# A change to a kernel

A Trainium2 kernel in raw Bass. Each change is traced through the code before it is run; then its result is given, and at the end why.

## The inputs

From the reference program:

~~~python
kernel_name = 'mk_hybrid_d1_jaxref_r8_fc9cd8'
~~~

The reference program's inputs, by name, type and shape:

~~~text
L0_attn_a_x: float32 [1, 1024, 256]
L0_attn_a_wq: float32 [2048, 256]
L0_attn_a_wk: float32 [512, 256]
L0_attn_a_wv: float32 [512, 256]
L0_attn_a_wo: float32 [256, 2048]
L0_attn_b_in_proj_w: float32 [1156, 256]
L0_attn_b_conv_w: float32 [640, 4]
L0_attn_b_conv_b: float32 [640]
L0_attn_b_dt_bias: float32 [4]
L0_attn_b_A_log: float32 [4]
L0_attn_b_D: float32 [4]
L0_attn_b_norm_w: float32 [512]
L0_attn_b_out_proj_w: float32 [256, 512]
L0_ffn_gate_w: float32 [8, 256]
L0_ffn_w_up: float32 [704, 256]
L0_ffn_w_gate: float32 [704, 256]
L0_ffn_w_down: float32 [256, 704]
L0_ffn_up_A: float32 [8, 16, 256]
L0_ffn_up_B: float32 [8, 704, 16]
L0_ffn_gate_A: float32 [8, 16, 256]
L0_ffn_gate_B: float32 [8, 704, 16]
L0_ffn_down_A: float32 [8, 16, 704]
L0_ffn_down_B: float32 [8, 256, 16]
~~~

## The kernel

This version passes the check below. Parts that the changes do not touch are left out, as marked.

~~~python
from contextlib import ExitStack
import numpy as np
import concourse.bass as bass
from concourse import mybir
F32 = mybir.dt.float32
F32R = mybir.dt.float32r
BF16 = mybir.dt.bfloat16
U16 = mybir.dt.uint16
U32 = mybir.dt.uint32
ALU = mybir.AluOpType
ACT = mybir.ActivationFunctionType
AX = mybir.AxisListType
P = 128
T = 1024
NT = T // P
D = 256
KB = D // P
HALF = T // 2
HT = NT // 2
HI, LO = 0, 1
TERMS = ((HI, HI), (HI, LO), (LO, HI))
LN_EPS = 1e-5
MASKED = -1e30
HEADS, KV, HD = 16, 4, 128
GROUP = HEADS // KV
SINK, WINDOW = 4, 32
QB, NB_Q = 30, 3
QT_LEN = QB * NB_Q
KB_WIN = QB + WINDOW
# ... lines 30 to 34 left out
NKEY = SINK + KWIN
# ... lines 36 to 41 left out
EXPERTS, RANK, HID = 8, 16, 704
# ... lines 43 to 45 left out
ALPHA = 2.0
SLOTS = 2
INNER, NH, STATE, CONV = 512, 4, 64, 4
CB = 6
INP_COLS = INNER + INNER + 2 * P
C_ID, C_AFTER, C_UPTO, C_ONES = (P * i for i in range(4))
B_ID, B_ECOL, B_M0 = 0, P, 2 * P
# ... lines 53 to 59 stand in the diff
FB_UP, FB_GT, FB_UPB, FB_GTB = 0, KB * P, 2 * KB * P, 2 * KB * P + P
FB_DN = FB_GTB + P
FB_DA = FB_DN + D
FB = FB_DA + ER
F_DB = F_BLK + HB * FB
# ... lines 65 to 69 left out
def build(nc, ins, out, phases=4):
    ctx = ExitStack()
    with ctx:
# ... lines 73 to 80 left out
        def at(name, shape, dt, offset):
            return nc.alloc_sbuf_tensor_at(name, shape, dt, offset=offset)
        cf_all = keep("const_f32", [P, 4 * P], F32)
        cf = cf_all[:, :]
        gw_hl = keep("router_w_hl", [P, GW_PAD], F32R)
        cb_bits = keep("const_bf16_bits", [P, B_END], U16)
        cb = cb_bits[:, :].bitcast(BF16)
        par = keep("params", [P, PR_END], F32)
# ... lines 89 to 102 left out
        A_W = A_PR + -(-(3 * NB_Q * KBLK * 4) // 32) * 32 + 1056
        A_Q = A_W + 32768
# ... lines 105 to 111 left out
        identb = cb[:, B_ID:B_ID + P]
        ones = cf[:, C_ONES:C_ONES + P]
        PS = ctx.enter_context(nc.psum_tensor("psum", [P, 8, 512], F32))
        def bank(i):
            return PS[:, i, :]
        xT = at("xT_hl", [P, 2, KB, T], F32R, A_X)
        xn_in_xT = at("xn", [P, 2, KB, T], F32, A_X)
        def f32(ap):
            return ap.bitcast(F32)
# ... lines 121 to 125 left out
        def spread(ap, n):
            return ap.rearrange("p (a o) -> p a o", o=1).broadcast_to([ap.shape[0], ap.shape[1], n])
        def repeat(ap, n):
            return ap.rearrange("p (o a) -> p o a", o=1).broadcast_to([ap.shape[0], n, ap.shape[1]])
        s_x = [sem("x_half0"), sem("x_half1")]
        s_cf, s_cb, s_par, s_out = sem("const_f32_in"), sem("const_bf16_in"), sem("params_in"), sem("out_stored")
        s_init, s_gwh, s_gwl = sem("init"), sem("router_w_hi"), sem("router_w_lo")
# ... lines 133 to 193 left out
        def attention():
# ... lines 195 to 198 left out
            raw = at("w_raw", [P, 4, 1024], F32, A_W + 16384)
# ... lines 200 to 231 left out
            def part(n, which):
# ... lines 233 to 267 left out
            def sync(e):
                for n, name in enumerate(loads):
                    if n >= 4:
                        e.wait_ge(s_wl, n - 3)
                    src = {"wk": ins["wk"], "wv": ins["wv"]}.get(name)
                    if src is None:
                        src = ins[name[:2]][int(name[2])]
# ... lines 275 to 292 left out
            def gather(e, copy, which, k):
                src = xT[:, which, k, :]
# ... lines 295 to 297 left out
            def pe(e):
# ... lines 299 to 314 left out
                def queries(n):
                    g, h = n // (2 * GROUP), n % GROUP
                    half = n // GROUP % 2
# ... lines 318 to 413 left out
            def act(e):
# ... lines 415 to 422 left out
                def q_evac(n):
                    h, half, g = n % GROUP, n // GROUP % 2, n // (2 * GROUP)
# ... lines 425 to 429 left out
                    e.activation(qT[:, HALF * half:HALF * half + HALF, h], bank(6), ACT.Copy,
                                 scale=float(HD) ** -0.5).then_inc(s_qt, 1)
                def exps(u):
# ... lines 433 to 435 left out
                    rows, parts, p = probs(u)
# ... lines 437 to 442 left out
                for j in range(NJ):
                    if j in FIRST_UNITS:
                        exps(FIRST_UNITS[j])
                    e.wait_ge(s_v, j + 1)
                    e.activation(v_hl[0:NK[j], HI, j, :], bank(4 + j % 2)[0:NK[j], :], ACT.Copy).then_inc(s_vhi, 1)
                    if j < GROUP:
                        q_evac(j)
# ... lines 450 to 456 stand in the diff
                    if u >= 2:
                        e.wait_ge(s_o, u - 1)
                    e.activation(pT_hl[0:nk, u % 2, HI, 0:n], bank(2 + u % 2)[0:nk, 0:n], ACT.Copy).then_inc(s_phi, 1)
                def oT_hi(u):
# ... lines 461 to 466 left out
                    e.activation(out_view(oT_hl[:, HI], j), out_psum(u, j), ACT.Copy).then_inc(s_ohi, 1)
# ... lines 468 to 480 left out
            def dve(e):
# ... lines 482 to 496 left out
                def recip(u):
                    rows, parts, p = probs(u)
# ... lines 499 to 505 left out
                def row_max(u):
                    g, j = units[u]
                    rows, parts, masked = probs(u)
# ... lines 509 to 516 left out
                    e.tensor_tensor(masked, bank(u % 2)[0:rows, 0:n].rearrange("p (n k) -> p n k", n=parts),
                                    (cb[0:rows, B_M0:B_M1] if j == 0 else cb[0:rows, B_M1:B_END])
                                    .rearrange("p (n k) -> p n k", n=parts), ALU.add).then_inc(s_mask, 1)
# ... lines 520 to 522 left out
                    e.tensor_reduce(NEGM[0:rows, u % 4, 0:parts], masked, AX.X, ALU.max, negate=True).then_inc(s_max, 1)
                for j in range(NJ):
                    if j in FIRST_UNITS:
                        row_max(FIRST_UNITS[j])
                    e.wait_ge(s_vhi, j + 1)
                    e.tensor_tensor(v_hl[0:NK[j], LO, j, :], bank(4 + j % 2)[0:NK[j], :],
                                    f32(v_hl[0:NK[j], HI, j, :]), ALU.subtract).then_inc(s_vlo, 1)
# ... lines 530 to 536 stand in the diff
                    e.wait_ge(s_phi, u + 1)
                    e.tensor_tensor(pT_hl[0:nk, u % 2, LO, 0:n], bank(2 + u % 2)[0:nk, 0:n],
                                    f32(pT_hl[0:nk, u % 2, HI, 0:n]), ALU.subtract).then_inc(s_plo, 1)
                def oT_lo(u):
                    g, j = units[u]
                    e.wait_ge(s_ohi, u + 1)
                    e.tensor_tensor(out_view(oT_hl[:, LO], j), out_psum(u, j), f32(out_view(oT_hl[:, HI], j)),
                                    ALU.subtract).then_inc(s_olo, 1)
                def add(n):
# ... lines 546 to 548 left out
                    e.tensor_tensor(x[:, n % NT, :], bank(7)[:, 0:D], x[:, n % NT, :], ALU.add).then_inc(s_add, 1)
# ... lines 550 to 566 left out
            def pool(e):
                def gather_keys(w):
# ... lines 569 to 572 left out
                    k0 = kT[:, g, Q0[j] - WINDOW:T]
# ... lines 574 to 576 left out
                def normalise(u):
                    rows, parts, p = probs(u)
# ... lines 579 to 586 left out
                    wide = bass.AP(z.tensor, z.offset + SINK, [z.ap[0], (NKEY + QB, NB_Q), (1, KB_WIN)])
# ... lines 588 to 628 left out
        F_EVENTS = dict(lg=2, lgt=2, lgr=2, lgc=2, m8=NT, ix=NT, ixf=2, hot=4, mt=1, mtT=1, gm=1, dg=1, nm=1, nmc=1, ex=SLOTS, sum=1,
                        rs=1, wt=1, wb=4, wbc=4, u=4, uhi=4, ulo=4, mk=4, mk0=2, mk1=4, um_dve=4, um_pool=12,
                        da=2, dd0=4, dd=2, dh=2, dl=2, y=2, add=4)
        F_EVENTS |= {n: 2 * HB for n in "a b d sil0 sil1 t0 t1 ch0 ch1 mix mxh mxl".split()} | dict(chh=4 * HB, chl=4 * HB)
        FS = {n: sem(f"ffn_{n}") for n in F_EVENTS}
        def ffn(tag, first, before):
# ... lines 635 to 683 left out
            def half(h):
                return slice(HALF * h, HALF * h + HALF)
# ... lines 686 to 852 left out
            def act(e):
# ... lines 854 to 857 left out
                def a_hi(h, parts=(0, 1)):
                    for which in parts:
                        need(e, "u", 2 * h + which + 1)
                        e.activation(us_hl[:, h, which, HI, :], bank(4 + which), ACT.Copy,
                                     scale=ALPHA).then_inc(FS["uhi"], 1)
# ... lines 863 to 879 left out
                def silu(i, s):
                    need(e, "ab"[s], i + 1)
                    if i >= 1:
                        need(e, f"t{s}", i)
                    e.activation(sil[:, s, :], bank(i % 2), ACT.Silu).then_inc(FS[f"sil{s}"], 1)
# ... lines 885 to 923 left out
            def dve(e):
# ... lines 925 to 976 left out
                e.tensor_tensor(WT, EX, spread(RS, NT), ALU.mult).then_inc(FS["wt"], 1)
# ... lines 978 to 1012 left out
                def add(h):
# ... lines 1014 to 1088 left out
        def mixer(before):
            GAP = A_V + 2 * F_END * 4
# ... lines 1091 to 1098 left out
            sd = at("ssd_small", [P, 13 * 32], F32, GAP + 4096)
            assert GAP + 4096 + 13 * 128 <= A_W
            zs = at("silu_z", [P, NH, T], F32, A_W + 8192)
            dt_in = at("dt_in", [P, T], F32, A_W + 24576)
            cb_pre = at("conv_cb", [P, T], F32, A_W + 28672)
            xs = at("xs", [P, NH, T], F32, A_Q + 32768)
            xsD = at("xs_D", [P, NH, T], F32, A_Q + 49152)
            bcT = at("bcT", [P, 2, T], F32, A_Q + 65536)
# ... lines 1107 to 1120 stand in the diff
            g_hi = at("g_hi", [P, NH, P], F32R, slots.pop(0))[:, :, :]
# ... lines 1122 to 1153 stand in the diff
                else:
                    e.wait_ge(S["ipz"], others.index(n) + 1)
            def piece(n):
                return slice(M_CUTS[n], M_CUTS[n + 1])
            def w_part(b, which, k):
# ... lines 1159 to 1162 left out
            W_ORDER = ("0", "out", "z", "c")
            def w_hi0(e):
                e.wait_ge(S["raw"], 16 * 4)
                e.activation(w0[HI], m_raw[:, piece(0)], ACT.Copy).then_inc(S["wh"], 1)
            def w_lo0(e):
                e.wait_ge(S["wh"], W_ORDER.index("0") + 1)
                e.tensor_tensor(w0[LO], m_raw[:, piece(0)], f32(w0[HI]), ALU.subtract).then_inc(S["wl"], 1)
            def w_hi_out(e):
                for h in range(NH):
                    o = M_OUT + h * D
                    m = e.activation(w_out[HI][:, h * D:(h + 1) * D], m_raw[:, o:o + D], ACT.Copy,
                                     scale=par[:, PR_NW + h:PR_NW + h + 1])
                m.then_inc(S["wh"], 1)
            def w_lo_out(e):
                e.wait_ge(S["wh"], W_ORDER.index("out") + 1)
# ... lines 1178 to 1195 left out
            def in_proj(e, n):
                b, h = order[n]
                e.wait_ge(S["wl"], W_ORDER.index("0" if b < 2 else "c" if b < CB else "z") + 1)
                former = [m for m in range(n) if IN_BANK[m] == IN_BANK[n]]
                if former:
                    bank_taken(e, former[-1])
                for k in range(KB):
                    m = three(e, bank(IN_BANK[n]), lambda w: w_part(b, w, k), lambda w: xT[:, w, k, half(h)],
                              k == 0, k == KB - 1)
                m.then_inc(S["ip"], 1)
# ... lines 1206 to 1213 left out
            def half(h):
                return slice(HALF * h, HALF * h + HALF)
            def tile(c):
                return slice(P * c, P * c + P)
            def sync(e):
                before["um0_done"](e)
                for n in range(4):
                    e.dma_start(m_raw[:, piece(n)], ins["ssd"][:, piece(n)]).then_inc(S["raw"], 16)
            def pe(e):
                for n in range(4, 7):
                    in_proj(e, n)
                before["free"](e)
                in_proj(e, 7)
                ln["tr"](e, 1)
# ... lines 1228 to 1264 stand in the diff
                    if c:
                        e.wait_ge(S["X"], c)
                    for h in range(NH):
# ... lines 1268 to 1280 stand in the diff
                        e.wait_ge(S["st"], c)
                        e.wait_ge(S["y"], c)
                    e.wait_ge(S["X"], c + 1)
                    for h in range(NH):
                        m = e.matmul(bank(4)[:, tile(h)], xd[c % 2][:, h, :], wt[c % 2][:, h, :], start=h == 0,
                                     stop=c == 0 and h == NH - 1, skip_group_check=True)
                    if c:
                        for h in range(NH):
                            m = e.matmul(bank(4)[:, tile(h)], st[c % 2][:, h, :], ce[c % 2][:, h, :], start=False,
                                         stop=h == NH - 1, skip_group_check=True)
                    m.then_inc(S["Y"], 1)
                    if c < NT - 1:
                        e.wait_ge(S["xdd"], c + 1)
                        e.wait_ge(S["bt"], c + 1)
                        e.matmul(bank(5), btok[:, c % 2, :], xdd[c % 2].rearrange("p h l -> p (h l)"),
                                 start=True, stop=True).then_inc(S["St"], 1)
                def project(c):
                    if c == 0:
# ... lines 1299 to 1308 stand in the diff
                        m = three(e, bank(6 + c % 2)[:, 0:D], lambda w: (g_hi, g_lo)[w][:, h, :],
                                  lambda w: w_out[w][:, h * D:(h + 1) * D], h == 0, h == NH - 1)
                    m.then_inc(S["O"], 1)
                for i in range(NT + 3):
                    if i < NT:
# ... lines 1314 to 1322 left out
            def act(e):
                def last_tap(n):
                    b, h = order[n]
                    e.wait_ge(S["ip"], n + 1)
                    if n == 0:
                        before["tt_done"](e)
                    if h == 0:
                        e.activation(halo[:, b, :], bank(IN_BANK[n])[:, HALF - TAPS:HALF], ACT.Copy)
                    tap = PR_CW + CONV * b + CONV - 1
                    e.activation(dst(b)[:, half(h)], bank(IN_BANK[n]), ACT.Identity, scale=par[:, tap:tap + 1],
                                 bias=par[:, PR_CB + b:PR_CB + b + 1]).then_inc(S["tap"], 1)
# ... lines 1334 to 1337 left out
                def silu_z(n):
                    b, h = order[n]
                    e.wait_ge(S["ip"], n + 1)
                    e.activation(zs[:, b - CB, half(h)], bank(IN_BANK[n]), ACT.Silu).then_inc(S["ipz"], 1)
                def silu(i):
                    b, h = order[convs[i]]
                    e.wait_ge(S["cv"], cv_count(i + 1))
                    if h:
                        e.wait_ge(S["join"], CONVS.index(b) + 1)
                    if b == 0:
                        e.wait_ge(S["bcz"], 1)
                        for n, rows in enumerate((slice(STATE, P), slice(0, STATE))):
                            m = e.activation(bcT[0:STATE, n, half(h)], cb_pre[rows, half(h)], ACT.Silu)
                        m.then_inc(S["sl"], 1)
                        return
                    e.activation(dst(b)[:, half(h)], dst(b)[:, half(h)], ACT.Silu).then_inc(S["sl"], 1)
                last_tap(0)
                dt_copy(1)
                for n in range(2, 6):
                    silu_z(n)
                last_tap(6)
                last_tap(7)
                ln["hi"](e, 1)
                silu(0)
# ... lines 1362 to 1390 stand in the diff
                        e.wait_ge(S["de"], c + 1)
# ... lines 1392 to 1402 stand in the diff
                        e.activation(btok[:, c % 2, :], bank(2)[:, P:2 * P], ACT.Copy).then_inc(S["bt"], 1)
                        e.wait_ge(S["xt"], c + 1)
                        if c >= 2:
                            e.wait_ge(S["Y"], c - 1)
                        if c == 0:
                            e.wait_ge(S["dt_pool"], DT_DONE)
                        for h in range(NH):
                            m = e.activation(xd[c % 2][:, h, :], bank(3)[:, tile(h)], ACT.Copy,
                                             scale=DT[:, c * NH + h:c * NH + h + 1])
                        m.then_inc(S["X"], 1)
                    if 2 <= i <= NT - 1:
                        c = i - 1
# ... lines 1415 to 1425 stand in the diff
                        c = i - 2
                        e.wait_ge(S["g"], c + 1)
                        if c:
                            e.wait_ge(S["O"], c)
                        e.activation(g_hi, gy[c % 2], ACT.Copy).then_inc(S["ghi"], 1)
                        if c >= 2:
                            e.wait_ge(S["ss"], c - 1)
                        e.activation(g2[c % 2], gy[c % 2], ACT.Square).then_inc(S["g2"], 1)
                early(phase, "hi0", e)
# ... lines 1435 to 1480 stand in the diff
                        e.wait_ge(S["O"], c + 1)
                        e.tensor_scalar(VE[:, c:c + 1], bank(6 + c % 2)[:, D:D + 1], 1.0 / INNER, 1e-5, ALU.mult,
# ... lines 1483 to 1501 stand in the diff
                        e.tensor_tensor(g_lo, gy[c % 2], f32(g_hi), ALU.subtract).then_inc(S["glo"], 1)
                    if 1 <= i <= NT:
                        c = i - 1
                        new = st[(c + 1) % 2]
                        if c < NT - 1:
                            e.wait_ge(S["St"], c + 1)
                            add = bank(5).rearrange("p (h l) -> p h l", h=NH)
                            if c:
                                e.wait_ge(S["st1"], c)
                                e.wait_ge(S["Y"], c)
                                e.tensor_tensor(new, add, st_t, ALU.add).then_inc(S["st"], 1)
                            else:
                                e.tensor_copy(new, add).then_inc(S["st"], 1)
                        e.wait_ge(S["Y"], c + 1)
                        if c >= 2:
                            e.wait_ge(S["glo"], c - 1)
                            e.wait_ge(S["g2"], c - 1)
                        e.wait_ge(S["xd"], (NH - 1) * (1 if c < HT else 2))
                        e.wait_ge(S["xda"], 1 if c < HT else 2)
                        e.tensor_tensor(gy[c % 2], bank(4).rearrange("p (h l) -> p h l", h=NH), xsD[:, :, tile(c)],
                                        ALU.add).then_inc(S["y"], 1)
                    if i == NT + 3:
                        early(phase, "logits_copy0", e)
                    if i >= 4:
                        c = i - 4
                        e.wait_ge(S["ri"], c + 1)
                        e.scalar_tensor_tensor(out=x[:, c, :], in0=bank(6 + c % 2)[:, 0:D], scalar=RI[:, c:c + 1],
                                               in1=x[:, c, :], op0=ALU.mult, op1=ALU.add).then_inc(S["fin"], 1)
# ... lines 1530 to 1536 left out
            t3 = lambda a: a.rearrange("p (t h) -> p t h", h=NH)
            def pool(e):
                before["free"](e)
                e.memset(bcT[:, :, :], 0.0).then_inc(S["bcz"], 1)
                ln["rstd"](e, 1)
                for i, b in enumerate(CONVS):
                    e.wait_ge(S["tap"], i + 1)
                    tap = lambda k: par[:, PR_CW + CONV * b + k:PR_CW + CONV * b + k + 1]
                    e.tensor_scalar(carry[:, b, :], halo[:, b, :], tap(0), None, ALU.mult)
                    e.tensor_scalar(parts[:, b, 0:2], halo[:, b, 1:3], tap(1), None, ALU.mult)
                    e.tensor_scalar(parts[:, b, 2:3], halo[:, b, 2:3], tap(2), None, ALU.mult).then_inc(S["part"], 1)
                    e.wait_ge(S["part"], 2 * i + 1)
# ... lines 1549 to 1562 stand in the diff
                    e.wait_ge(S["sl"], i + 1)
                    e.tensor_scalar(xsD[:, n, half(h)], xs[:, n, half(h)], par[:, PR_D + n:PR_D + n + 1], None,
                                    ALU.mult).then_inc(S["xd"], 1)
                done = [0]
                def step(i):
                    i.then_inc(S["dt_pool"], 1)
                    done[0] += 1
                    e.wait_ge(S["dt_pool"], done[0])
                def join(i):
                    b, h = order[convs[NC // 2 + i]]
                    out = dst(b)[:, HALF:HALF + TAPS]
                    e.wait_ge(S["cv"], cv_count(NC // 2 + i + 1))
                    e.wait_ge(S["carry"], i + 1)
                    e.tensor_tensor(out, out, carry[:, b, :], ALU.add).then_inc(S["join"], 1)
                e.wait_ge(S["dt_dve"], 2)
                step(e.tensor_scalar(RL, V, 0.0, None, ALU.max))
                e.wait_ge(S["dt_act"], 2)
                step(e.tensor_scalar(U1, E1, 1.0, None, ALU.add))
                step(e.tensor_scalar(D1, U1, -1.0, None, ALU.add))
                step(e.tensor_scalar(Z1, D1, 0.0, None, ALU.is_equal))
                step(e.tensor_tensor(N1, D1, Z1, ALU.add))
                step(e.tensor_scalar(AN, AN, -1.0, None, ALU.mult))
                e.wait_ge(S["dt_dve"], 3)
                step(e.tensor_tensor(SP, R1, E1, ALU.mult))
                e.wait_ge(S["dt_act"], 3)
# ... lines 1588 to 1602 stand in the diff
                    if i >= 4:
# ... lines 1604 to 1615 stand in the diff
                                        ALU.mult).then_inc(S["xdd"], 1)
                    if c < NH - 1:
                        make_xd(NC // 2 + 1 + c)
                    if 1 <= i <= NT:
# ... lines 1620 to 1630 stand in the diff
            phase.update(w_hi0=w_hi0, w_lo0=w_lo0, w_hi_out=w_hi_out, w_lo_out=w_lo_out, w_hi_in=w_hi_in,
                         w_lo_z=w_lo_z, w_lo_conv=w_lo_conv, in_proj0=in_proj0, in_proj_z0=in_proj_z0)
            phase.update(sync=sync, pe=pe, act=act, dve=dve, pool=pool, spare=5, banks_free=banks_free,
                         banks_free2=banks_free2, us_free=lambda e: e.wait_ge(S["y"], NT),
                         x_ready=lambda e, t: e.wait_ge(S["fin"], t + 1),
                         xt_free=lambda e, h: e.wait_ge(S["ip"], 2 * NB),
# ... lines 1637 to 1650 left out
        def _(e):
            for h in range(2):
                rows = ins["x"][HALF * h:HALF * h + HALF, :].rearrange("(t p) d -> p t d", p=P)
                e.dma_start(x[:, HT * h:HT * h + HT, :], rows).then_inc(s_x[h], 16)
# ... lines 1655 to 1659 left out
            for t in range(0, NT, 2):
                last["x_ready"](e, t + 1)
                rows = out[P * t:P * (t + 2), :].rearrange("(t p) d -> p t d", p=P)
# ... lines 1663 to 1687 left out
def constants():
    r, c = np.arange(P)[:, None], np.arange(P)[None, :]
    cf = np.concatenate([r == c, r > c, r <= c, np.ones((P, P))], 1)
    m0 = [(c <= q) & ((c < SINK) | (c >= q - WINDOW + 1)) for q in (QB0 * i + r // GROUP for i in range(NB_Q0))]
    k = np.arange(KBLK)[None, :]
    w = k - SINK - WINDOW
    q = r // GROUP
    m1 = (k < SINK) | ((w <= q) & (w >= q - WINDOW + 1))
    drop = lambda m: np.where(np.concatenate(m, 1), 0.0, MASKED)
# ... lines 1697 to 1702 stand in the diff
    kmaj = lambda w: w.T.reshape(-1, P, w.shape[0]).transpose(1, 0, 2)
    flat = lambda w: np.ascontiguousarray(w.reshape(P, -1))
    padh = lambda w, ax: np.concatenate(
        [w, np.zeros([HIDP - HID if n == ax else s for n, s in enumerate(w.shape)], f)], ax)
# ... lines 1707 to 1711 left out
    per_block = zip(blocks(kmaj(padh(a["ffn_w_up"], 0)), P), blocks(kmaj(padh(a["ffn_w_gate"], 0)), P),
                    blocks(padh(eb(a["ffn_up_B"]), 1), P), blocks(padh(eb(a["ffn_gate_B"]), 1), P),
                    kmaj(padh(a["ffn_w_down"], 1)).transpose(1, 0, 2),
                    kmaj(padh(er(a["ffn_down_A"]), 1)).transpose(1, 0, 2))
    ffn = [kmaj(er(a["ffn_up_A"])), kmaj(er(a["ffn_gate_A"]))] + [w for b in per_block for w in b] + [eb(a["ffn_down_B"])]
    ip = a["attn_b_in_proj_w"]
    z, xbc, dt = ip[:INNER], ip[INNER:2 * INNER + 2 * STATE], ip[2 * INNER + 2 * STATE:]
    B, C = slice(INNER, INNER + STATE), slice(INNER + STATE, INNER + 2 * STATE)
    fill = lambda w: np.concatenate([w, np.zeros((P - w.shape[0],) + w.shape[1:], f)])
    order = lambda w, dt: np.concatenate([w[C], w[B], fill(dt), w[:INNER]])
    cw, cbias = order(a["attn_b_conv_w"], np.zeros((0, CONV), f)), order(a["attn_b_conv_b"], np.zeros(0, f))
# ... lines 1723 to 1729 stand in the diff
        "par": np.concatenate([flat(np.ascontiguousarray(p)) for p in par], 1),
        "wk": flat(kmaj(a["attn_a_wk"])), "wv": flat(kmaj(a["attn_a_wv"])),
        "wq": np.stack([flat(kmaj(wq[g * gw:(g + 1) * gw])) for g in range(KV)]),
        "wo": np.stack([flat(kmaj(wo[:, g * gw:(g + 1) * gw])) for g in range(KV)]),
        "ffn": np.concatenate([flat(p) for p in ffn], 1),
        "ssd": np.concatenate([flat(kmaj(np.concatenate([order(xbc, dt), z])).reshape(P, KB, -1, P).transpose(0, 2, 1, 3)), flat(kmaj(a["attn_b_out_proj_w"]))], 1),
    }
def kernel(**inputs):
# ... lines 1738 to 1741 left out
    ins = {k[3:]: nc.dram_tensor(k, v.shape, mybir.dt.from_np(v.dtype), kind="ExternalInput").ap()
# ... lines 1743 to 1747 left out
~~~

## The check

Each version is built for the chip and then run in the instruction-level simulator with its race detector on. The run must end, and the outputs must be finite and agree with the reference within bounds. A version can fail by a data race, a semaphore race, a deadlock, NaN or inf, wrong values, a read of memory that it has not written, or a refusal by the build. The simulator fills memory that was never written with NaN and refuses most reads of bytes that still belong to an earlier tile.

## Change 1, to the kernel above

~~~diff
--- before.py
+++ after.py
@@ -53,7 +53,9 @@
 B_M1 = B_M0 + GROUP * P
 B_END = B_M1 + NB_Q * KBLK
 PR_CW, PR_CB, PR_NW, PR_D, PR_DTB, PR_AL, PR_GW = 0, 24, 30, 34, 38, 42, 46
-PR_END = PR_GW + KB * EXPERTS
+PR_CS = PR_GW + KB * EXPERTS
+CS_LO, CS_RA, CS_RB, CS_LA, CS_LB = (PR_CS + n for n in (0, 1, 5, 9, 17))
+PR_END = PR_CS + 25
 GW_PARTS = 2 * KB * EXPERTS
 GW_PAD = GW_PARTS - EXPERTS + P
 F_UPA, F_GTA, F_BLK = 0, KB * P, 2 * KB * P
@@ -450,7 +452,7 @@
                 e.wait_ge(s_par, 16)
                 e.wait_ge(s_cf, 16)
                 e.activation(gw_hl[:, GW_PARTS:], cf[:, 0:GW_PAD - GW_PARTS], ACT.Copy, scale=0.0)
-                e.activation(gw_hl[:, 0:GW_PARTS // 2], par[:, PR_GW:PR_END], ACT.Copy).then_inc(s_gwh, 1)
+                e.activation(gw_hl[:, 0:GW_PARTS // 2], par[:, PR_GW:PR_CS], ACT.Copy).then_inc(s_gwh, 1)
                 def pT_hi(u):
                     n, nk = GROUP * QN[units[u][1]], NK[units[u][1]]
                     e.wait_ge(s_t, u + 1)
@@ -530,7 +532,7 @@
                     if j in RECIPS:
                         recip(RECIPS[j])
                 e.wait_ge(s_gwh, 1)
-                e.tensor_tensor(gw_hl[:, GW_PARTS // 2:GW_PARTS], par[:, PR_GW:PR_END], f32(gw_hl[:, 0:GW_PARTS // 2]),
+                e.tensor_tensor(gw_hl[:, GW_PARTS // 2:GW_PARTS], par[:, PR_GW:PR_CS], f32(gw_hl[:, 0:GW_PARTS // 2]),
                                 ALU.subtract).then_inc(s_gwl, 1)
                 def pT_lo(u):
                     n, nk = GROUP * QN[units[u][1]], NK[units[u][1]]
@@ -1107,14 +1109,19 @@
             halo = small[:, 0:CB * (CONV - 1)].rearrange("p (b k) -> p b k", b=CB)
             parts = small[:, 64:64 + CB * (CONV - 1)].rearrange("p (b k) -> p b k", b=CB)
             carry = small[:, 32:32 + CB * (CONV - 1)].rearrange("p (b k) -> p b k", b=CB)
-            V, AV, E1, U1, L1, D1, Z1, N1, R1, SP, DT, AA, RL = (sd[:, 32 * i:32 * i + 32] for i in range(13))
-            AAH, AAL = V, AV
+            V, AV, E1, U1, L1, D1, Z1, N1, R1, SP, DT, DA, RL = (sd[:, 32 * i:32 * i + 32] for i in range(13))
             AN, VE, RI = sm[:, 0:4], sm[:, 8:16], sm[:, 16:24]
             slots = ([A_Q + 2048 * i for i in range(7)] + [A_Q + 16384 + 2048 * i for i in range(8)]
                      + [A_W + 2048 * i for i in range(4)] + [A_W + 24576, A_W + 26624, A_W + 28672])
             def pair(name, dt=F32):
                 return [at(f"{name}{n}", [P, NH, P], dt, slots.pop(0))[:, :, :] for n in range(2)]
-            ar_hi, Lm, ecs, xd, xdd, wt = (pair(n, F32R if n == "ar_hi" else F32) for n in ("ar_hi", "decay", "expcs", "x_dt", "x_dt_decay", "w_mix"))
+            slots = slots[2:4] + slots[6:]
+            a_rep = at("a_repeated", [P, P], F32, A_Q)[:, :]
+            cm = at("cumsum_hl", [P, P], F32R, A_Q + 512)[:, :]
+            rhs_cs = at("cumsum_rhs", [P, NH, P], F32R, A_Q + 1024)[:, :, :]
+            sel = at("cumsum_sel", [P, 2, P], F32R, A_Q + 3072)
+            mask_b = at("mask_bf16", [P, NH, P], BF16, A_Q + 73728)[:, :, :]
+            Lm, xd, xdd, wt = (pair(n) for n in ("decay", "x_dt", "x_dt_decay", "w_mix"))
             CONVS = [0] + list(range(2, CB))
             ce, st, gy = (pair(n) for n in ("c_exp", "state", "gated"))
             g2 = [at(f"gated_sq{n}", [P, NH, P], F32, slots.pop(0))[:, :, :] for n in range(2)]
@@ -1122,32 +1129,36 @@
             g_lo = at("g_lo", [P, NH, P], F32R, slots.pop(0))[:, :, :]
             st_t = at("state_decayed", [P, NH, P], F32, A_W + 30720)[:, :, :]
             assert not slots
-            ar_lo = at("ar_lo", [P, NH, P], F32R, A_Q + 73728)[:, :, :]
-            after_r, ones_r = (at(n, [P, P], F32R, A_Q + 14336 + o)[:, :] for n, o in (("after_r", 0), ("ones_r", 512)))
-            cbm = at("c_b_masked", [P, P], F32, A_Q + 79872)[:, :]
             btok = at("b_tok", [P, 2, P], F32, A_Q + 80384)
             assert A_Q + 81408 <= 229344
             TAPS = CONV - 1
+            SUMMED = NT - 2
             dst = lambda b: cb_pre[:, :] if b == 0 else xs[:, b - 2, :]
-            names = ("xda cbm arl cst raw wh wl bcz ip tap ipz part carry join cv sl xd dt dt_dve dt_pool dt_act ar de L G xt X xdd wt ce Y St st1 st y g ghi glo g2 ss "
+            names = ("xda cs cm rhs mb sel gs da raw wh wl bcz ip tap ipz part carry join cv sl xd dt dt_dve dt_pool dt_act de L G xt X xdd wt ce Y St st1 st y g ghi glo g2 ss "
                      "ve ri O fin bt").split()
             S = {n: sem(f"ssd_{n}") for n in names}
             ln = layer_norm(before["x_ready"], before["xt_free"], ((0, 2), (1, 3)),
                             lambda e, h: before["banks_free"](e) if h == 0 else e.wait_ge(S["ipz"], 5))
             phase = {"next": {}}
             upto = cf[:, C_UPTO:C_UPTO + P]
-            after = cf[:, C_AFTER:C_AFTER + P]
-            DT_DONE = 13
+            DT_DONE = 11
             NB = CB + NH
             order = ([(b, 0) for b in (0, 1, 6, 7, 8, 9, 2, 3, 4, 5)]
                      + [(b, 1) for b in (1, 0, 2, 3, 4, 5, 6, 7, 8, 9)])
-            IN_BANK = [0, 2, 1, 3, 6, 1, 2, 4, 5, 0, 6, 1, 3, 2, 4, 5, 6, 0, 1, 3]
+            IN_BANK = [0, 2, 1, 3, 6, 1, 2, 4, 5, 0, 6, 1, 3, 2, 4, 5, 6, 7, 6, 7]
             is_conv = lambda b: b != 1 and b < CB
             convs = [n for n, (b, h) in enumerate(order) if is_conv(b)]
             others = [n for n, (b, h) in enumerate(order) if not is_conv(b)]
             NC = len(convs)
+            CONV_RUNS = ((0,), (1,), (2, 3), (4,), (5,), (6, 7), (8, 9))
+            def cv_at(i, tap):
+                done = 0
+                for run in CONV_RUNS:
+                    if i in run:
+                        return done + (tap - 1) * len(run) + run.index(i) + 1
+                    done += TAPS * len(run)
             def cv_count(i):
-                return TAPS * i
+                return cv_at(i - 1, TAPS)
             def bank_taken(e, n):
                 if n in convs:
                     e.wait_ge(S["cv"], cv_count(convs.index(n) + 1))
@@ -1228,37 +1239,41 @@
                 in_proj(e, 8)
                 in_proj(e, 9)
                 ln["ready"](e, 1)
-                for n in range(10, 14):
+                for n in range(10, 12):
                     in_proj(e, n)
                 bank_taken(e, 10)
                 for t in range(NT):
                     m = e.transpose(bank(7)[:, t * NH:(t + 1) * NH], dt_in[0:NH, t * P:(t + 1) * P], ident[0:NH, 0:NH])
                 m.then_inc(S["dt"], 1)
-                for n in range(14, 2 * NB):
+                for n in range(12, 16):
+                    in_proj(e, n)
+                e.wait_ge(S["dt_pool"], DT_DONE)
+                e.matmul(bank(0)[:, 0:P], a_rep, upto, start=True, stop=True)
+                e.matmul(bank(0)[:, P:P + NT * NH], ones, a_rep[:, 0:NT * NH], start=True, stop=True).then_inc(S["cs"], 1)
+                for n in range(16, 2 * NB):
                     in_proj(e, n)
                 def keep_busy(n):
                     for _ in range(n):
-                        e.matmul(bank(7), identb, cb[:, 0:512], start=True, stop=True)
+                        e.matmul(bank(6), identb, cb[:, 0:512], start=True, stop=True)
                 def decays(c):
-                    e.wait_ge(S["ar"], c + 1)
-                    e.wait_ge(S["arl"], c + 1)
+                    e.wait_ge(S["sel"], c + 1)
+                    if c == 0:
+                        e.wait_ge(S["rhs"], 1)
+                        e.wait_ge(S["da"], 1)
+                        e.wait_ge(S["mb"], 1)
+                        e.wait_ge(S["cv"], cv_count(6))
+                    else:
+                        e.wait_ge(S["ce"], c)
+                    rows = rhs_cs.rearrange("p h l -> p (h l)")
+                    e.matmul(bank(0), sel[:, c % 2, :], rows, start=True, stop=False)
+                    e.matmul(bank(0), identb, mask_b.rearrange("p h l -> p (h l)"), start=False, stop=True)
+                    e.matmul(bank(1), sel[0:2 * NT * NH, c % 2, :], rows[0:2 * NT * NH, :], start=True,
+                             stop=True).then_inc(S["de"], 1)
                     if c == 0:
                         e.wait_ge(S["cv"], cv_count(8))
-                        e.wait_ge(S["ipz"], len(others))
-                        e.wait_ge(S["cst"], 1)
-                    else:
-                        e.wait_ge(S["L"], 2 * c)
-                    rhs = [a.rearrange("p h l -> p (h l)") for a in (ar_hi[c % 2], ar_lo)]
-                    for w in (HI, LO):
-                        e.matmul(bank(0), after_r, rhs[w], start=w == HI, stop=w == LO)
-                    for w in (HI, LO):
-                        m = e.matmul(bank(1), ones_r, rhs[w], start=w == HI, stop=w == LO)
-                    m.then_inc(S["de"], 1)
-                    if c == 0:
                         e.wait_ge(S["sl"], NC // 2)
                         e.wait_ge(S["bcz"], 1)
                     else:
-                        e.wait_ge(S["cbm"], c)
                         e.wait_ge(S["bt"], c)
                     e.matmul(bank(2)[:, 0:P], bcT[:, 0, tile(c)], bcT[:, 1, tile(c)], start=True, stop=True)
                     e.transpose(bank(2)[:, P:2 * P], bcT[:, 0, tile(c)], ident).then_inc(S["G"], 1)
@@ -1268,13 +1283,9 @@
                         m = e.transpose(bank(3)[:, tile(h)], xs[:, h, tile(c)], ident)
                     m.then_inc(S["xt"], 1)
                     if c == 0:
-                        e.wait_ge(S["dt_dve"], 1)
-                        keep_busy(4)
-                        e.wait_ge(S["cv"], cv_count(9))
-                        keep_busy(7)
-                        e.wait_ge(S["cv"], cv_count(10))
-                        keep_busy(7)
-                        e.wait_ge(S["sl"], NC)
+                        e.wait_ge(S["ipz"], len(others))
+                        keep_busy(10)
+                        e.wait_ge(S["cv"], cv_count(NC))
                 def outputs(c):
                     e.wait_ge(S["ce"], c + 1)
                     if c:
@@ -1299,10 +1310,12 @@
                         e.wait_ge(S["wl"], W_ORDER.index("out") + 1)
                     if c >= 2:
                         e.wait_ge(S["fin"], c - 1)
-                    e.wait_ge(S["g2"], c + 1)
-                    for h in range(NH):
+                    folded = c < SUMMED
+                    e.wait_ge(S["gs"] if folded else S["g2"], 2 * (c + 1) if folded else c + 1)
+                    heads = 1 if folded else NH
+                    for h in range(heads):
                         m = e.matmul(bank(6 + c % 2)[:, D:D + 1], g2[c % 2][:, h, :], ones[:, 0:1], start=h == 0,
-                                     stop=h == NH - 1)
+                                     stop=h == heads - 1)
                     m.then_inc(S["ss"], 1)
                     e.wait_ge(S["glo"], c + 1)
                     for h in range(NH):
@@ -1362,29 +1375,28 @@
                 last_tap(8)
                 last_tap(9)
                 silu(1)
-                silu(2)
                 dt_copy(10)
+                e.activation(AN, par[:, PR_AL:PR_AL + NH], ACT.Exp).then_inc(S["dt_act"], 1)
                 last_tap(11)
-                last_tap(12)
-                last_tap(13)
-                e.activation(AN, par[:, PR_AL:PR_AL + NH], ACT.Exp).then_inc(S["dt_act"], 1)
                 e.wait_ge(S["dt_dve"], 2)
                 e.activation(E1, AV, ACT.Exp, scale=-1.0).then_inc(S["dt_act"], 1)
-                last_tap(14)
+                last_tap(12)
                 e.wait_ge(S["dt_pool"], 2)
                 e.activation(L1, U1, ACT.Ln).then_inc(S["dt_act"], 1)
+                last_tap(13)
+                last_tap(14)
+                silu(2)
+                silu_z(16)
+                silu(3)
+                silu_z(17)
+                silu(4)
+                silu_z(18)
                 last_tap(15)
-                e.activation(after_r, after, ACT.Copy)
-                e.activation(ones_r, ones, ACT.Copy).then_inc(S["cst"], 1)
-                silu(3)
-                silu(4)
-                silu_z(16)
-                silu_z(17)
+                silu_z(19)
                 silu(5)
-                silu_z(18)
-                silu_z(19)
-                for i in range(6, NC):
-                    silu(i)
+                silu(6)
+                e.wait_ge(S["cs"], 1)
+                e.activation(DA, bank(0)[:, P:P + NT * NH], ACT.Exp).then_inc(S["da"], 1)
                 for i in range(NT + 2):
                     c = i
                     if c < NT:
@@ -1392,11 +1404,8 @@
                         if c >= 2:
                             e.wait_ge(S["xdd"], c - 1)
                             e.wait_ge(S["ce"], c - 1)
-                        if c >= 3:
-                            e.wait_ge(S["st1"], c - 2)
                         e.activation(Lm[c % 2].rearrange("p h l -> p (h l)"), bank(0), ACT.Exp).then_inc(S["L"], 1)
-                        e.activation(ecs[c % 2].rearrange("p h l -> p (h l)"), bank(1),
-                                     ACT.Exp).then_inc(S["L"], 1)
+                        e.activation(bank(1), bank(1), ACT.Exp).then_inc(S["L"], 1)
                         e.wait_ge(S["G"], c + 1)
                         if c >= 2:
                             e.wait_ge(S["St"], c - 1)
@@ -1415,11 +1424,13 @@
                         e.wait_ge(S["st"], c)
                         for h in range(NH):
                             m = e.activation(st_t[:, h, :], st[c % 2][:, h, :], ACT.Copy,
-                                             scale=ecs[c % 2][:, h, P - 1:P])
+                                             scale=DA[:, c * NH + h:c * NH + h + 1])
                         m.then_inc(S["st1"], 1)
+                    if i == 0:
+                        for n in range(7, NC):
+                            silu(n)
                     if i in (0, HT - 1):
                         h = i // (HT - 1)
-                        e.wait_ge(S["sl"], NC)
                         e.activation(xsD[:, NH - 1, half(h)], xs[:, NH - 1, half(h)], ACT.Copy,
                                      scale=par[:, PR_D + NH - 1:PR_D + NH]).then_inc(S["xda"], 1)
                     if i >= 2:
@@ -1435,46 +1446,47 @@
             def dve(e):
                 ln["stats"](e, *range(HT, NT))
                 ln["veps"](e, 1)
-                def conv(i):
-                    b, h = order[convs[i]]
-                    k0 = cv_count(i)
-                    src = bank(IN_BANK[convs[i]])
-                    out = dst(b)[:, half(h)]
-                    tap = lambda k: par[:, PR_CW + CONV * b + k:PR_CW + CONV * b + k + 1]
-                    e.wait_ge(S["tap"], i + 1)
+                def conv(*run):
                     for n, d in enumerate(range(1, CONV)):
-                        if n:
-                            e.wait_ge(S["cv"], k0 + n)
-                        e.scalar_tensor_tensor(out=out[:, d:HALF], in0=src[:, 0:HALF - d], scalar=tap(CONV - 1 - d),
-                                               in1=out[:, d:HALF], op0=ALU.mult, op1=ALU.add).then_inc(S["cv"], 1)
+                        for i in run:
+                            b, h = order[convs[i]]
+                            src = bank(IN_BANK[convs[i]])
+                            out = dst(b)[:, half(h)]
+                            tap = par[:, PR_CW + CONV * b + CONV - 1 - d:PR_CW + CONV * b + CONV - d]
+                            e.wait_ge(S["tap"], i + 1)
+                            if n:
+                                e.wait_ge(S["cv"], cv_at(i, n))
+                            e.scalar_tensor_tensor(out=out[:, d:HALF], in0=src[:, 0:HALF - d], scalar=tap,
+                                                   in1=out[:, d:HALF], op0=ALU.mult, op1=ALU.add).then_inc(S["cv"], 1)
                 conv(0)
                 ln["norm"](e, 1)
                 conv(1)
                 ln["lo"](e, 1)
-                for i in range(2, NC // 2):
-                    conv(i)
+                conv(2, 3)
                 e.wait_ge(S["dt"], 1)
                 e.tensor_tensor(t3(V), t3(bank(7)[:, 0:NT * NH]), repeat(par[:, PR_DTB:PR_DTB + NH], NT),
                                 ALU.add).then_inc(S["dt_dve"], 1)
                 e.wait_ge(S["dt_dve"], 1)
                 e.scalar_tensor_tensor(out=AV, in0=V, scalar=-1.0, in1=V, op0=ALU.mult,
                                        op1=ALU.max).then_inc(S["dt_dve"], 1)
-                conv(5)
-                conv(6)
+                conv(4)
                 e.wait_ge(S["dt_pool"], 5)
                 e.reciprocal(R1, N1).then_inc(S["dt_dve"], 1)
-                conv(7)
-                def make_ar(c):
-                    if c == 0:
-                        e.wait_ge(S["ip"], 2 * NB)
-                        e.wait_ge(S["dt_pool"], DT_DONE)
+                conv(5)
+                def select(c):
                     if c >= 2:
                         e.wait_ge(S["de"], c - 1)
-                    e.tensor_tensor(ar_hi[c % 2], repeat(upto, NH), spread(AAH[:, c * NH:(c + 1) * NH], P),
-                                    ALU.mult).then_inc(S["ar"], 1)
-                make_ar(0)
-                conv(NC - 2)
-                conv(NC - 1)
+                    e.tensor_scalar(sel[:, c % 2, :], f32(cm), par[:, CS_LA + c:CS_LA + c + 1],
+                                    par[:, CS_LB + c:CS_LB + c + 1], ALU.mult, ALU.add).then_inc(S["sel"], 1)
+                e.wait_ge(S["cs"], 1)
+                e.tensor_copy(cm, bank(0)[:, 0:P]).then_inc(S["cm"], 1)
+                e.wait_ge(S["cm"], 1)
+                e.scalar_tensor_tensor(out=cm, in0=f32(cm), scalar=par[:, CS_LO:CS_LO + 1], in1=bank(0)[:, 0:P],
+                                       op0=ALU.mult, op1=ALU.add).then_inc(S["cm"], 1)
+                e.wait_ge(S["cm"], 2)
+                select(0)
+                conv(6, 7)
+                conv(8, 9)
                 for i in range(NT + 4):
                     if i >= 4:
                         c = i - 4
@@ -1483,19 +1495,16 @@
                                         ALU.add).then_inc(S["ve"], 1)
                     c = i
                     if c + 1 < NT:
-                        make_ar(c + 1)
+                        select(c + 1)
                     if c < NT:
                         if c >= 2:
                             e.wait_ge(S["Y"], c - 1)
-                        e.wait_ge(S["bt"], c + 1)
-                        if c:
-                            e.wait_ge(S["wt"], c)
-                        e.tensor_tensor(cbm, bank(2)[:, 0:P], upto, ALU.mult).then_inc(S["cbm"], 1)
-                        e.wait_ge(S["cbm"], c + 1)
+                        e.wait_ge(S["G"], c + 1)
+                        e.wait_ge(S["L"], 2 * c + 1)
+                        e.tensor_tensor(wt[c % 2], repeat(bank(2)[:, 0:P], NH), Lm[c % 2], ALU.mult).then_inc(S["wt"], 1)
                         e.wait_ge(S["L"], 2 * c + 2)
-                        e.tensor_tensor(wt[c % 2], repeat(cbm, NH), Lm[c % 2], ALU.mult).then_inc(S["wt"], 1)
-                        e.tensor_tensor(ce[c % 2], ecs[c % 2], repeat(bcT[:, 1, tile(c)], NH),
-                                        ALU.mult).then_inc(S["ce"], 1)
+                        e.tensor_tensor(ce[c % 2], bank(1).rearrange("p (h l) -> p h l", h=NH),
+                                        repeat(bcT[:, 1, tile(c)], NH), ALU.mult).then_inc(S["ce"], 1)
                     if 2 <= i < NT + 2:
                         c = i - 2
                         e.wait_ge(S["ghi"], c + 1)
@@ -1549,14 +1558,6 @@
                     e.tensor_tensor(carry[:, b, 0:2], carry[:, b, 0:2], parts[:, b, 0:2], ALU.add).then_inc(S["part"], 1)
                     e.wait_ge(S["part"], 2 * i + 2)
                     e.tensor_tensor(carry[:, b, 0:1], carry[:, b, 0:1], parts[:, b, 2:3], ALU.add).then_inc(S["carry"], 1)
-                def make_ar_lo(c):
-                    if c == 0:
-                        e.wait_ge(S["ip"], convs[NC // 2] + 1)
-                        e.wait_ge(S["dt_pool"], DT_DONE)
-                    else:
-                        e.wait_ge(S["de"], c)
-                    e.tensor_tensor(ar_lo, repeat(upto, NH), spread(AAL[:, c * NH:(c + 1) * NH], P),
-                                    ALU.mult).then_inc(S["arl"], 1)
                 def make_xd(i):
                     b, h = order[convs[i]]
                     n = b - 2
@@ -1588,15 +1589,23 @@
                 step(e.tensor_tensor(N1, L1, Z1, ALU.add))
                 step(e.tensor_tensor(SP, N1, SP, ALU.mult))
                 step(e.tensor_tensor(DT, SP, RL, ALU.add))
-                step(e.tensor_tensor(t3(AA), t3(DT), repeat(AN, NT), ALU.mult))
-                step(e.tensor_copy(AAH.bitcast(F32R), AA))
-                step(e.tensor_tensor(AAL, AA, AAH, ALU.subtract))
-                make_ar_lo(0)
+                e.wait_ge(S["wl"], len(W_ORDER))
+                wide = [P, 4, NT, NH]
+                step(e.tensor_tensor(a_rep.rearrange("p (q t h) -> p q t h", q=4, h=NH),
+                                     DT.rearrange("p (o t h) -> p o t h", o=1, h=NH).broadcast_to(wide),
+                                     AN.rearrange("p (o u h) -> p o u h", o=1, u=1).broadcast_to(wide), ALU.mult))
+                e.wait_ge(S["ip"], 12)
+                e.tensor_scalar(mask_b, repeat(upto, NH), -1.0, -MASKED, ALU.add, ALU.mult).then_inc(S["mb"], 1)
                 join(0)
+                e.wait_ge(S["cm"], 2)
+                for h in range(NH):
+                    m = e.tensor_scalar(rhs_cs[:, h, :], f32(cm), par[:, CS_RA + h:CS_RA + h + 1],
+                                        par[:, CS_RB + h:CS_RB + h + 1], ALU.mult, ALU.add)
+                m.then_inc(S["rhs"], 1)
+                join(1)
                 for i in range(1, NH):
                     make_xd(i)
-                    join(i)
-                join(NH)
+                    join(i + 1)
                 for i in range(NT + 4):
                     if i == NT:
                         early(phase, "rstd0", e)
@@ -1604,12 +1613,10 @@
                         c = i - 4
                         e.wait_ge(S["ve"], c + 1)
                         e.tensor_tensor(RI[:, c:c + 1], VE[:, c:c + 1], minus_half[:, 0:1], ALU.pow).then_inc(S["ri"], 1)
-                    if i + 1 < NT:
-                        make_ar_lo(i + 1)
                     c = i
                     if c < NT - 1:
                         e.wait_ge(S["X"], c + 1)
-                        e.wait_ge(S["L"], 2 * c + 2)
+                        e.wait_ge(S["L"], 2 * c + 1)
                         if c >= 2:
                             e.wait_ge(S["St"], c - 1)
                         e.tensor_tensor(xdd[c % 2], xd[c % 2], Lm[c % 2][:, :, P - 1:P].broadcast_to([P, NH, P]),
@@ -1620,11 +1627,18 @@
                         c = i - 1
                         e.wait_ge(S["y"], c + 1)
                         e.tensor_tensor(gy[c % 2], gy[c % 2], zs[:, :, tile(c)], ALU.mult).then_inc(S["g"], 1)
+                    if 2 <= i < SUMMED + 2:
+                        c = i - 2
+                        e.wait_ge(S["g2"], c + 1)
+                        q = g2[c % 2]
+                        e.tensor_tensor(q[:, 0:2, :], q[:, 0:2, :], q[:, 2:4, :], ALU.add).then_inc(S["gs"], 1)
+                        e.wait_ge(S["gs"], 2 * c + 1)
+                        e.tensor_tensor(q[:, 0, :], q[:, 0, :], q[:, 1, :], ALU.add).then_inc(S["gs"], 1)
             def banks_free(e):
                 e.wait_ge(S["L"], 2 * NT)
                 e.wait_ge(S["st"], NT - 1)
             def banks_free2(e):
-                e.wait_ge(S["cbm"], NT)
+                e.wait_ge(S["ce"], NT)
                 e.wait_ge(S["bt"], NT)
                 e.wait_ge(S["y"], NT)
             phase.update(early_stages(ln))
@@ -1697,6 +1711,14 @@
     cb = np.concatenate([r == c, np.broadcast_to(c // RANK, (P, P)), drop(m0), drop([m1] * NB_Q)], 1)
     bits = cb.astype(np.float32).view(np.uint32) >> 16
     return cf.astype(np.float32), bits.astype(np.uint16)
+def cumsum_parts():
+    k = np.arange(P)
+    quarter, chunk, head = k // 32, k % 32 // NH, k % NH
+    at_head = (head[:, None] == np.arange(NH)[None, :]) * 1.0
+    at_chunk = (chunk[:, None] == np.arange(NT)[None, :]) * 1.0
+    later, lo = (quarter >= 2)[:, None], (quarter % 2 == 1)[:, None]
+    return np.concatenate([-1.0 * lo, at_head * ~later, at_head * later, -at_chunk * later, at_chunk * ~later],
+                          1).astype(np.float32)
 def pack(i):
     a = {k.removeprefix("L0_"): np.asarray(v) for k, v in i.items()}
     f = np.float32
@@ -1723,7 +1745,7 @@
     row = lambda v: np.broadcast_to(v[None, :], (P, v.shape[0]))
     par = [cw.reshape(CB, P, CONV).transpose(1, 0, 2), cbias.reshape(CB, P).T,
            a["attn_b_norm_w"].reshape(NH, P).T, row(a["attn_b_D"]), row(a["attn_b_dt_bias"]), row(a["attn_b_A_log"]),
-           kmaj(a["ffn_gate_w"])]
+           kmaj(a["ffn_gate_w"]), cumsum_parts()]
     cf, cb = constants()
     return {
         "x": a["attn_a_x"].reshape(T, D), "cf": cf, "cb": cb,
~~~

### Trace

1. The hunks in order.
- Constants: `PR_CS`, five `CS_*` column starts, and `PR_END` grows by 25.
- Router weights: the slices end at `PR_CS`.
- Mixer buffers: `AA` becomes `DA`. `ar_hi`, `ecs`, `ar_lo`, `cbm`, `after_r` and `ones_r` go; `a_rep`, `cm`, `rhs_cs`, `sel` and `mask_b` come. Semaphores `cs cm rhs mb sel gs da` are new.
- `DT_DONE` 11, new `IN_BANK`, `CONV_RUNS`, `cv_at`.
- PE: dt transposes after projection 11, cumsum matmuls in bank 0, `decays` rewritten, `keep_busy` on bank 6, folded norm sum.
- ACT: reordered prologue, `DA`, `exp` in place in bank 1, `silu(7..9)` inside i == 0.
- DVE: interleaved `conv`, `select`, `cm`; `wt` reads bank 2 and `ce` reads bank 1 directly.
- Pool: `a_rep`, `mask_b`, `rhs_cs`, folding of `g2`. Then `banks_free2`, `cumsum_parts` and `par`.

2. Slots. The list had 7+8+4+3 = 22 entries. `slots[2:4] + slots[6:]` leaves 18; four pairs, three pairs, two `g2`, `g_hi` and `g_lo` take 8+6+2+2 = 18. Each survivor keeps its old address. `a_rep` 0..511, `cm` 512..1023, `rhs_cs` 1024..3071 and `sel` 3072..4095 past A_Q fit the old `ar_hi` pair. `mask_b` is 1024 bytes in the old `ar_lo`, and Pool waits for `ip` 12 first, as `convs[5] + 1` = 12 did. `a_rep` waits for all four `wl`. The place of `m_raw` is left out, but that wait covers the last printed weight reads.

3. Parameters. `cumsum_parts` gives 1+4+4+8+8 = 25 columns with starts 0, 1, 5, 9, 17, which match `CS_*`.

4. Is the algebra right? `a_rep.T @ upto` puts the running sum of (chunk, head) on row q·32+4t+h. `cm` holds the high part in quarters 0 and 2, and bank minus high in 1 and 3. `rhs_cs` is that sum on early rows of the head and 1 on late ones. `sel` is 1 on early rows of the chunk and -cm on late ones. The product is cs[l] - cs[m]. The mask is (upto-1)·1e30, which is 0 or -1e30, added through `identb`. Rows 0:64 give cs[l] alone. `DA` is exp of the totals at column 4c+h. All values are finite.

5. Counts. Pool steps: RL, U1, D1, Z1, N1, AN, SP, N1, SP, DT, a_rep = 11. `cv_count`: 3, 6, 11, 12, 15, 18, 23, 24, 29, 30. For the run (2, 3), increments 7..12 are (2,1),(3,1),(2,2),(3,2),(2,3),(3,3), so `cv_at(2,3)` = 11 is right.

6. Does the prologue deadlock? PE reaches the dt transposes after `ip` 12 and `ipz` 6; DVE needs taps 3 and 4, then `dt`; ACT does `last_tap(11)`, then `dt_dve` 2. `last_tap(12)` needs `ip` 13, which PE gives before waiting for `dt_pool` 11. Ln, tap 13 and tap 14 follow. The projections 16 to 19 alternate with `silu_z` on banks 6 and 7. `silu(6)` needs cv 23 and join 2; Pool gets `cm` 2 before join(1), and DVE runs `conv(6, 7)` after `select(0)`. No cycle appears.

7. Bank reuse in the prologue. Projection 17 uses bank 7 without a former user, but the wait for `dt_pool` 11 stands ahead and implies `dt_dve` 1. The cumsum in bank 0 follows projection 9: `conv(4)` precedes `R1` on strict-FIFO DVE, and `dt_pool` 11 depends on `R1`. Do `DA` on ACT and `cm` on DVE read bank 0 together? `silu(6)` before `DA` waits for cv 23, which DVE posts after both `cm` instructions. They are ordered.

8. Removed `sl` NC waits. PE transposes `xs` of chunk 4 after `X` 4, issued by ACT after `silu(9)`. ACT's own read of `xs` at i = 3 follows G 3 (`decays(2)` after `ce` 2, after L 4), so `silu(9)` is complete. The i = 0 read follows PE's `sl` 5 and G 1.

9. Folded sum. Pool waits for `g2` c+1, then `gs` 2c+1 before its second add. PE waits for 2(c+1) for c < 6. ACT rewrites the slot after `ss` c-1. At c = 6, 7 PE uses four heads again. This agrees.

10. Steady loop, banks 0 and 1. `decays(c)` waits for `ce` c, which DVE posts after L 2c, so the exponentials are finished. At c = 3 that is `ce` 3 after L 6. `banks_free` omits `ce`, yet DVE issues `ce` of chunk 7 before the seventh `st` in i = 7, so `st` 7 covers the last bank 1 read. `wt` and `ce` each have only one PSUM input, which VectorE may take.

11. Steady loop, bank 2. PE writes `bank(2)[:, 0:P]` and `bank(2)[:, P:2 * P]`, then increments `G`. ACT waits `G` c+1 and reads `bank(2)[:, P:2 * P]` into `btok`. DVE formerly had `e.wait_ge(S["bt"], c + 1)` before its read of `bank(2)[:, 0:P]`. That wait is gone; now it has `G` c+1 and `L` 2c+1. Does either order the two reads? At c = 0, ACT posts L 1, runs the bank 1 exponential (L 2), then `btok`. DVE may start `wt` at L 1 and G 1, and nothing makes it wait for `bt` 1. In the other direction ACT waits directly ahead of the copy only for `G` and, from c = 2, `St` c-1; neither follows `wt` of chunk c. At c = 3, `St` 2 concerns chunk 1. At c = 7 it is the same.

12. The columns are disjoint, but "PSUM — Partial Sum Buffer" says any two of the engines on one bank and quadrant at once raise a collision, ScalarE read with VectorE read included and also at disjoint columns. Both reads cover all four quadrants. `wt` streams 512 elements and the bank 1 exponential is also 512, so `btok` can begin while `wt` still reads. The pair is unordered in each of eight chunks.

13. Weighing. Arithmetic, counts, slots and reuse closed. What remains is the ACT/DVE pair on bank 2, whose only ordering was the removed `bt` wait. The forecast is a PSUM bank conflict at chunk 0. The doubt is whether the detector counts two reads.

Verdict before the run: it fails with a data race (chance of passing: 42 in 100).

### Result

The version failed with a data race.

~~~text
PsumBankConflict: PSUM bank conflict (core 0): DVE READ(psum) and the earlier Activation READ(psum) both use PSUM bank 2, partitions 0-31, and nothing orders them: the earlier instruction is Activation instruction #427 and engine DVE is only synchronized with Activation instructions through #425.
Prior Instruction I-4740 : ACT Activation wait:S[ssd_G]>=1 out=[dt.float32@b_tok_132_set:[[256, 128], [1, 128]]] in=[dt.float32@psum_set+1152:[[4096, 128], [1, 128]], 0, 1, 0] func=ActivationFunctionType.Copy  update:S[ssd_bt]++1
Current Instruction I-6506 : DVE TensorTensor wait:S[ssd_L]>=1 out=[dt.float32@w_mix0_119_set:[[512, 128], [1, 512]]] in=[dt.float32@psum_set+1024:[[4096, 128], [0, 4], [1, 128]], dt.float32@decay0_113_set:[[512, 128], [1, 512]]] op=AluOpType.mult  update:S[ssd_wt]++1
~~~

## Trying a fix

Steps 11 and 12 found it: Activation #427 is the `btok` copy from `psum_set+1152`, the DVE instruction is `wt` from `psum_set+1024`, and `ssd_L` 1 orders DVE only through #425. DVE must wait for `bt` c+1 before `wt`.

~~~diff
--- before.py
+++ after.py
@@ -1502,4 +1502,5 @@
                         e.wait_ge(S["G"], c + 1)
                         e.wait_ge(S["L"], 2 * c + 1)
+                        e.wait_ge(S["bt"], c + 1)
                         e.tensor_tensor(wt[c % 2], repeat(bank(2)[:, 0:P], NH), Lm[c % 2], ALU.mult).then_inc(S["wt"], 1)
                         e.wait_ge(S["L"], 2 * c + 2)
~~~

`bt` c+1 comes from the copy itself, so both reads of bank 2 are ordered in all eight chunks; the next chunk's copy follows PE's `G`, which follows `ce`. The copy needs only `G` and `St` c-1 of chunk c-2, so no cycle arises. For chunk 0, `bt` precedes `silu(7)`. Remaining risk is a fault in a later chunk or an omitted stage that this stop hid, and the new numerics; both look modest. Chance of passing: 88 in 100.

The patched version passed the check.

The pass confirms that `bt` c+1 orders the pair and closes no cycle; the patched version was not run on a chip. The patch cures the fault. `bt` follows the bank 1 exponential on ACT, so `wt` can no longer overlap it, and the `G` wait is now redundant. The forecast's "needs only" omits that ACT, ahead of the copy, also waits for `de` c+1 and, from c = 2, `xdd` and `ce` c-1.

## Why change 1 failed

The PSUM page of the Trainium skill gives the rule: two engines that access one bank and quadrant at the same time collide, ScalarE read against VectorE read included, disjoint columns too. Before the change, `e.wait_ge(S["bt"], c + 1)` before the `cbm` read kept these reads apart; the change merged `cbm` into `wt` and dropped it. If they overlap, a chip raises `PSUM_COLLISION` and may return wrong data. The overlap on a chip is not run.

The trace in hindsight. Steps 11 and 12 decided it, and the patched version's pass bears them out. Recounts hold: 18 slots, 11 Pool steps, the `cv_count` list ending in 30, and `cv_at(2,3)` = 11. Step 13's doubt, "whether the detector counts two reads", is settled: it does. The order claimed in step 7 for bank 0 holds by the printed code, through cv 23 posted after both `cm` instructions; the message does not speak of it. Step 2 rests partly on the place of `m_raw`, which is left out, and says so.

To carry over. When a change fuses or moves a PSUM read and replaces its wait by an earlier semaphore, check every other engine's access to the same quadrants of that bank, reads at disjoint columns included, and not only the producer of the data.
